# A change to a kernel

A Trainium2 kernel in raw Bass. Each change is traced through the code before it is run; then its result is given, and at the end why.

## The inputs

From the reference program:

~~~python
kernel_name = 'mk_sandwich_d1_jaxref_r4_6e304d'
~~~

The reference program's inputs, by name, type and shape:

~~~text
L0_attn_x: float32 [8, 1024, 256]
L0_attn_norm_w: float32 [256]
L0_attn_in_proj_w: float32 [256, 1024]
L0_attn_conv_w: float32 [512, 1, 4]
L0_attn_conv_b: float32 [512]
L0_attn_A_log: float32 [512, 16]
L0_attn_D: float32 [512]
L0_attn_x_proj_w: float32 [512, 33]
L0_attn_dt_proj_w: float32 [1, 512]
L0_attn_dt_proj_b: float32 [512]
L0_attn_out_proj_w: float32 [512, 256]
L0_ffn_gate_weight: float32 [16, 256]
L0_ffn_e_bias: float32 [16]
L0_ffn_gate_proj: float32 [16, 128, 256]
L0_ffn_up_proj: float32 [16, 128, 256]
L0_ffn_down_proj: float32 [16, 256, 128]
~~~

## The kernel

This version passes the check below. Parts that the changes do not touch are left out, as marked.

~~~python
from contextlib import ExitStack
import numpy as np
import concourse.bass as bass
from concourse import mybir
F32 = mybir.dt.float32
I32 = mybir.dt.int32
ALU = mybir.AluOpType
ACT = mybir.ActivationFunctionType
AX = mybir.AxisListType
P = 128
BATCH, SEQ, DM = (8, 1024, 256)
DI, NS, TAPS = (512, 16, 4)
NE, NG, DE, TOPK, TOPG = (16, 4, 128, 4, 2)
CH = 512
TB = CH // P
KM = DM // P
MT = DI // P
HALVES = SEQ // CH
NC = BATCH * HALVES
SG = 4
CB = P // SG
NSIG = NS // SG
NBETA = P // CB
GPC = MT * NSIG
NGRP = NC * GPC
HIST = TAPS - 1
NH, NTH, NWD = (3, 3, 4)
DVE_CONV = (0, 1)
PE_CONV = (2, 3)
MOFF = 10
LN_EPS, RMS_EPS = (1e-05, 1e-06)
RSQRT_MAGIC = float(1597463007)
assert NSIG == 4 and NBETA == 4 and MT == 4 and NE == GPC and KM == 2 and TB == 4
FILLS = ['b2', 'k2', 'r0', 'r1', 'b3', 'k3', 'z0', 'xp', 'x0', 'x1', 'rt', 'db', 'z1', 'ct', 'z2', 'z3', 'xT0', 'xT1', 'b0', 'b1']
E_FILLS = ('xT0', 'xT1', 'b0', 'b1')
P_FILLS = ('r0', 'r1', 'x0', 'x1', 'rt', 'ct')
FREED_BY = dict(xT0='xT0', xT1='xT1', b0='tap0', b1='tap1', b2='raw2', b3='raw3', k2='tap2', k3='tap3', z0='z0', z1='z1', z2='z2', z3='z3', xp='xd', db='dt', r0='rev0', r1='rev1', x0='x2T0', x1='x2T1', rt='sig', ct='cmT')
def in_e(p):
    return 0 <= p + 2 < NC
def in_f(p):
    return 0 <= p + 1 < NC
def in_p(p):
    return 0 <= p - 1 < NC
def fills_of(p):
    return [f for f in FILLS if (in_e(p) if f in E_FILLS else in_p(p) if f in P_FILLS else in_f(p))]
FILL_NO = {pf: k for k, pf in enumerate([(p, f) for p in range(-2, NC + 1) for f in fills_of(p)])}
FILL_AT = {k: pf for pf, k in FILL_NO.items()}
def rsqrt_names(tag):
    return [f'{tag}_half', f'{tag}_guess'] + [f'{tag}_{s}{n}' for n in range(3) for s in ('a', 'b', 'y')]
class Steps:
    def __init__(self, sem, names):
        self.sem, self.names, self.per = (sem, names, len(names))
        assert len(set(names)) == len(names)
    def at(self, c, name):
        return c * self.per + self.names.index(name) + 1
def sandwich_kernel(nc, x, w_in, w_out, w_gu, w_dn, w_x, w_rt, cols, alog, ebias, consts, sel_dt, out):
    with ExitStack() as ctx:
        def sb(name, shape, dt=F32):
            return ctx.enter_context(nc.sbuf_tensor(name, shape, dt))
        def pb(name):
            return ctx.enter_context(nc.psum_tensor(name, [P, 512], F32))
        def sem(name):
            return ctx.enter_context(nc.semaphore(name))
        def scratch(name, shape):
            return nc.dram_tensor(name, shape, F32, kind='Internal').ap()
# ... lines 66 to 68 left out
        cm_d = scratch('cm_d', (NC * NE, CH))
        def tokens(t, c):
            return t.rearrange('(c b p) h -> c p b h', b=TB, p=P)[c]
        def channels(t, c):
            return t.rearrange('(c m p) t -> c p m t', m=MT, p=P)[c]
# ... lines 74 to 80 left out
        A = sb('A', [P, GPC * NBETA])
# ... lines 82 to 92 left out
        not_first = Cst[:, P + CB + NG * NG:P + CB + NG * NG + TB * NE]
        to_y = Cst[:, P + CB + NG * NG + TB * NE:]
        xin = sb('xin', [P, TB, DM])
        DX = sb('DX', [P, MT, CH])
        flat = DX[:, :, :].rearrange('p m t -> p (m t)')
        rn = flat[:, 0:TB * DM].rearrange('p (b h) -> p b h', b=TB)
        xT = sb('xT', [P, KM, CH])
        R = flat[:, 0:8 * TB * NE].rearrange('p (k e) -> p k e', k=8)
        my = sb('my', [P, TB, DM])[:, :, :]
        xd = sb('xd', [2 * NS + 1, CH])
        cmT = sb('cmT', [NE, CH])
        XB = sb('XB', [P, MT, HIST + CH])
        dt = XB[:, :, HIST:HIST + CH]
        XC = sb('XC', [P, 2, MT, CH])
        SZ = sb('SZ', [P, 2, MT, CH])
        ln1 = sb('ln1', [P, NC, 2, TB])
        e_s = sb('e_s', [P, 3, TB])
        e_nb = sb('e_nb', [P, TB])
        dtr = sb('dtr', [P, 2, NBETA, CH])
        dxr = sb('dxr', [P, 2, NBETA, CH])
# ... lines 113 to 116 left out
        x1 = sb('x1', [P, 2, TB, DM])
        x2T = sb('x2T', [P, 2, KM, CH])
        p_s = sb('p_s', [P, 3, TB])
        b_s = sb('b_s', [P, 3, TB])
# ... lines 121 to 132 left out
        MY = [pb('MY0'), pb('MY1')]
        e_dve = Steps(sem('e_dve'), ['w1', 'w2', 'rs', 'nbs', 'nbr'])
        n_dve = Steps(sem('n_dve'), rsqrt_names('r'))
        e_act = Steps(sem('e_act'), ['sum', 'nm', 'sq', 'xr'])
        f_act = Steps(sem('f_act'), ['xT0', 'xT1', 'raw0', 'tap0', 'raw1', 'tap1', 'raw2', 'tap2', 'raw3', 'tap3', 'z0', 'silu_x', 'xd', 'dt', 'z1', 'z2', 'z3', 'silu_z'])
        f_dve = Steps(sem('f_dve'), [f'c{k}{m}' for m in DVE_CONV for k in range(HIST)] + ['hist', 'dx'])
        fp_full = sem('fp_full')
        s_u, s_dA, s_h, s_keep, s_c, s_y, y_gate = (sem(k) for k in ('s_u', 's_dA', 's_h', 's_keep', 's_c', 's_y', 'y_gate'))
        route = ['den', 'score', 'sfc', 'ps', 't1', 't2', 'gs', 'ggt', 'geq', 'gq', 'ga', 'gr', 'gm', 'tmp', 'top', 'gt', 'eq', 'ng', 'cs', 'cn', 'ok', 'sel', 'w', 'ws', 'we', 'wr', 'comb']
        p_dve = Steps(sem('p_dve'), ['w1', 'nb', 'x1', 'Bw1'] + rsqrt_names('q') + ['Bnb'] + route)
        p_act = Steps(sem('p_act'), ['xn0', 'xn1', 'rev0', 'rev1', 'nm', 'sq', 'ro', 'sum2', 'nm2', 'sq2', 'x2', 'x2T0', 'x2T1', 'sig', 'cmT'])
        m_g, m_u, m_d, m_th, m_v, m_w, m_a = (sem(k) for k in ('m_g', 'm_u', 'm_d', 'm_th', 'm_v', 'm_w', 'm_a'))
        z_act = Steps(sem('z_act'), ['my', 'nm', 'sq', 'zn'])
        z_dve = Steps(sem('z_dve'), ['w1'] + rsqrt_names('r') + ['nb', 'out'])
        ld_w, ld_w2, w_act, w_dve = (sem(k) for k in ('ld_w', 'ld_w2', 'w_act', 'w_dve'))
        ld_xin = sem('ld_xin')
        ld_x = [sem(f'ld_x{k}') for k in range(2)]
        ld_dt = [sem(f'ld_dt{k}') for k in range(2)]
        ld_dx = [sem(f'ld_dx{k}') for k in range(4)]
        ld_B = [sem(f'ld_B{s}') for s in range(NSIG)]
        ld_C = [sem(f'ld_C{s}') for s in range(NSIG)]
        ld_cm = [sem(f'ld_cm{k}') for k in range(2)]
        ld_wd = [sem(f'ld_wd{k}') for k in range(NWD)]
        st_dt, st_dx, st_xd, st_cm = (sem(k) for k in ('st_dt', 'st_dx', 'st_xd', 'st_cm'))
        st_out = [sem(f'st_out{k}') for k in range(2)]
        block = ctx.enter_context(nc.Block())
        early = [(Cst, consts), (Cols, cols), (Win, w_in), (A, alog), (Wx, w_x), (SelDt, sel_dt)]
        late = [(Wout, w_out), (Wrt, w_rt), (Ebias, ebias), (Wgu, w_gu)]
        def filled(p, f):
            return FILL_NO[p, f] + 1
        def expert_at(G):
            q = G - GPC - MOFF
            return q if 0 <= q < NC * NE else None
        def groups():
            for p in range(-2, NC + 2):
                for g in range(GPC):
                    yield (p, g, p * GPC + g)
        @block.sync
        def _(sp):
            def load_weights(lot, done):
                for t, src in lot:
                    sp.dma_start(t[tuple((slice(None) for _ in src.shape))], src).then_inc(done, 16)
            def load_xin(c):
                if c > 0:
                    sp.wait_ge(fp_full, filled(c - 3, 'xT1'))
                sp.dma_start(xin[:, :, :], tokens(x, c)).then_inc(ld_xin, 16)
            def load_dt(M):
                if M % MT == 0:
                    sp.wait_ge(st_dt, 16 * (M // MT + 1))
                if M >= 2:
                    sp.wait_ge(s_dA, (M - 1) * NSIG * NBETA)
                src = dt_d.rearrange('(M c b) t -> M c (b t)', b=NBETA, c=CB)[M]
                sp.dma_start(dtr[:, M % 2, :, :].rearrange('p b t -> p (b t)'), src.unsqueeze(1).broadcast_to([CB, SG, NBETA * CH])).then_inc(ld_dt[M % 2], 16)
            def load_dx(M, k):
                if M % MT == 0:
                    sp.wait_ge(st_dx, 16 * (M // MT + 1))
                if M >= 2:
                    sp.wait_ge(s_u, (M - 1) * NSIG)
                src = dx_d.rearrange('(M c k b) t -> M k c (b t)', k=2, b=2, c=CB)[M, k]
                sp.dma_start(dxr[:, M % 2, 2 * k:2 * k + 2, :].rearrange('p b t -> p (b t)'), src.unsqueeze(1).broadcast_to([CB, SG, 2 * CH])).then_inc(ld_dx[2 * (M % 2) + k], 16)
            def load_B(c, s):
                if s == 0:
                    sp.wait_ge(st_xd, 16 * (c + 1))
                if c > 0:
                    sp.wait_ge(s_u, c * GPC - NSIG + s + 1)
                src = bc_d.rearrange('(c k s g) t -> c k s g t', c=NC, k=2, s=NSIG)[c, 0, s]
                sp.dma_start(Bb[:, s, :], src.unsqueeze(0).broadcast_to([CB, SG, CH])).then_inc(ld_B[s], 16)
            def load_C(c, s):
                if c > 0:
                    sp.wait_ge(s_c, c * GPC - NSIG + s + 1)
                src = bc_d.rearrange('(c k s g) t -> c k s g t', c=NC, k=2, s=NSIG)[c, 1, s]
                sp.dma_start(Cb[:, s, :], src.unsqueeze(0).broadcast_to([CB, SG, CH])).then_inc(ld_C[s], 16)
            def load_cm(q):
                if q % NE == 0:
                    sp.wait_ge(st_cm, 16 * (q // NE + 1))
                if q >= 2:
                    sp.wait_ge(m_a, q - 1)
                sp.dma_start(cmb[:, q % 2, :], cm_d[q].partition_broadcast(P)).then_inc(ld_cm[q % 2], 16)
            def load_wd(q):
                if q >= NWD:
                    sp.wait_ge(m_d, q - NWD + 1)
                sp.dma_start(Wdn[:, q % NWD, :], w_dn[:, q % NE, :]).then_inc(ld_wd[q % NWD], 16)
            load_xin(0)
            load_weights(early, ld_w)
            for p, g, G in groups():
# ... lines 218 to 224 left out
                if in_f(p):
                    if g == 8:
                        sp.wait_ge(f_act.sem, f_act.at(c, 'xd'))
                        sp.dma_start(bc_d.rearrange('(c r) t -> c r t', c=NC)[c], xd[0:2 * NS, :]).then_inc(st_xd, 16)
                    if g == 10:
                        sp.wait_ge(f_act.sem, f_act.at(c, 'dt'))
# ... lines 231 to 234 left out
                if in_p(p) and g == 10:
                    sp.wait_ge(p_act.sem, p_act.at(p - 1, 'cmT'))
                    sp.dma_start(cm_d.rearrange('(c e) t -> c e t', c=NC)[p - 1], cmT[:, :]).then_inc(st_cm, 16)
                if 0 <= p < NC:
                    M = p * MT
                    if g in (4, 8):
                        load_dt(M + g // NSIG + 1)
                        load_dx(M + g // NSIG + 1, 0)
                        load_dx(M + g // NSIG + 1, 1)
                    if g in (0, 1):
                        load_C(p, g + 2)
                if in_f(p) and g >= 12:
                    load_B(c, g - 12)
                if g == 14 and 0 <= p - 2 < NC:
                    sp.wait_ge(z_dve.sem, z_dve.at(p - 2, 'out'))
                    sp.dma_start(tokens(out, p - 2), x1[:, p % 2, :, :]).then_inc(st_out[p % 2], 16)
                if g == 1 and 0 < p + 2 < NC:
                    load_xin(p + 2)
                if in_f(p) and g == 13:
                    load_dt(c * MT)
                    load_dx(c * MT, 0)
                    load_dx(c * MT, 1)
                if in_f(p) and g == 14:
                    load_C(c, 0)
                if g == 15:
                    if 0 <= p < NC:
                        if p >= 2:
                            sp.wait_ge(st_out[p % 2], 16 * (p // 2))
                        sp.dma_start(x1[:, p % 2, :, :], tokens(x, p)).then_inc(ld_x[p % 2], 16)
                    if in_f(p):
                        load_C(c, 1)
                if 0 <= p < NC and g == 0:
                    load_dt(p * MT + 1)
                    load_dx(p * MT + 1, 0)
                    load_dx(p * MT + 1, 1)
                if p == 0 and g == 2:
                    load_weights(late, ld_w2)
            for k in range(2):
                sp.wait_ge(st_out[k], 16 * (NC // 2))
        @block.tensor
        def _(pe):
            pe.wait_ge(ld_w, 16 * len(early))
            pe.wait_ge(w_dve, 2)
            def bank_free(p, f):
                k = FILL_NO[p, f]
                if k > 0:
                    p0, f0 = FILL_AT[k - 1]
                    if f0 in P_FILLS:
                        pe.wait_ge(p_act.sem, p_act.at(p0 - 1, FREED_BY[f0]))
                    else:
                        pe.wait_ge(f_act.sem, f_act.at(p0 + (2 if f0 in E_FILLS else 1), FREED_BY[f0]))
            def e_turn(p, q):
                c = p + 2
                bank_free(p, f'xT{q}')
                if q == 0:
                    pe.wait_ge(e_act.sem, e_act.at(c, 'xr'))
                for b in range(TB):
                    mm = pe.transpose(FP[:, b * P:(b + 1) * P], xin[:, b, q * P:(q + 1) * P], ident)
                mm.then_inc(fp_full, 1)
            def f_in(p, f):
                c = p + (2 if f in E_FILLS else 1)
                bank_free(p, f)
                if f == 'b0':
                    pe.wait_ge(f_act.sem, f_act.at(c, 'xT1'))
                c0 = (int(f[1]) + (MT if f[0] == 'z' else 0)) * P
                for q in range(KM):
                    mm = pe.matmul(FP[:, :], Win[:, q, c0:c0 + P], xT[:, q, :], start=q == 0, stop=q == KM - 1)
                mm.then_inc(fp_full, 1)
            def f_conv(p, m):
                c = p + 1
                bank_free(p, f'k{m}')
                pe.wait_ge(f_act.sem, f_act.at(c, f'raw{m}'))
                if m == PE_CONV[0] and c > 0:
                    pe.wait_ge(f_dve.sem, f_dve.at(c - 1, 'hist'))
                for k in range(TAPS):
                    mm = pe.matmul(FP[:, :], Kdiag[:, PE_CONV.index(m) * TAPS + k, :], XB[:, m, k:k + CH], start=k == 0, stop=k == TAPS - 1)
                mm.then_inc(fp_full, 1)
            def f_x(p):
                c = p + 1
                bank_free(p, 'xp')
                pe.wait_ge(f_act.sem, f_act.at(c, 'silu_x'))
                for m in range(MT):
                    mm = pe.matmul(FP[0:2 * NS + 1, :], Wx[:, m, :], XC[:, c % 2, m, :], start=m == 0, stop=m == MT - 1)
                mm.then_inc(fp_full, 1)
            def f_dt(p):
                c = p + 1
                bank_free(p, 'db')
                pe.wait_ge(f_act.sem, f_act.at(c, 'xd'))
                pe.matmul(FP[:, :], SelDt[:, :], xd[:, :], start=True, stop=True).then_inc(fp_full, 1)
            def p_out(p, k):
                c = p - 1
                bank_free(p, f'r{k}')
                if k == 0:
                    pe.wait_ge(p_act.sem, p_act.at(c, 'xn1'))
                    pe.wait_ge(y_gate, (c + 1) * MT)
                for b in (2 * k, 2 * k + 1):
# ... lines 331 to 335 left out
            def p_turn(p, q):
                c = p - 1
                bank_free(p, f'x{q}')
                if q == 0:
                    pe.wait_ge(p_act.sem, p_act.at(c, 'x2'))
                for b in range(TB):
                    mm = pe.transpose(FP[:, b * P:(b + 1) * P], rn[:, b, q * P:(q + 1) * P], ident)
                mm.then_inc(fp_full, 1)
            def p_route(p):
                c = p - 1
                bank_free(p, 'rt')
                pe.wait_ge(p_act.sem, p_act.at(c, 'x2T1'))
                for b in range(TB):
                    for q in range(KM):
                        mm = pe.matmul(FP[:, b * NE:(b + 1) * NE], x2T[:, c % 2, q, b * P:(b + 1) * P], Wrt[:, q, :], start=q == 0, stop=q == KM - 1)
                mm.then_inc(fp_full, 1)
            def p_comb(p):
                c = p - 1
                bank_free(p, 'ct')
                pe.wait_ge(p_dve.sem, p_dve.at(c, 'comb'))
                for b in range(TB):
                    mm = pe.transpose(FP[0:NE, b * P:(b + 1) * P], comb[:, b * NE:(b + 1) * NE], ident)
                mm.then_inc(fp_full, 1)
            def gate(q):
                c, e = divmod(q, NE)
                if e == 0:
                    pe.wait_ge(p_act.sem, p_act.at(c, 'x2T1'))
                if q >= 1:
                    pe.wait_ge(m_v, q)
                for k in range(KM):
                    mm = pe.matmul(Gp[:, :], Wgu[:, k, e, 0:DE], x2T[:, c % 2, k, :], start=k == 0, stop=k == KM - 1)
                mm.then_inc(m_g, 1)
            def up(q):
                c, e = divmod(q, NE)
                if q >= 1:
                    pe.wait_ge(m_w, q)
                for k in range(KM):
                    mm = pe.matmul(Up[:, :], Wgu[:, k, e, DE:2 * DE], x2T[:, c % 2, k, :], start=k == 0, stop=k == KM - 1)
                mm.then_inc(m_u, 1)
            def down(q):
                c, e = divmod(q, NE)
                pe.wait_ge(m_a, q + 1)
                pe.wait_ge(ld_wd[q % NWD], 16 * (q // NWD + 1))
                if e == 0 and c > 0:
                    pe.wait_ge(z_act.sem, z_act.at(c - 1, 'my'))
                for b in range(TB):
                    mm = pe.matmul(MY[b // 2][:, (b % 2) * DM:(b % 2 + 1) * DM], th[:, q % NTH, b * P:(b + 1) * P], Wdn[:, q % NWD, :], start=e == 0 and b % 2 == 0, stop=e == NE - 1 and b % 2 == 1)
                mm.then_inc(m_d, 1)
# ... lines 384 to 394 left out
            for p, g, G in groups():
                F, R_ = (in_f(p), in_p(p))
# ... lines 397 to 435 left out
        def _(act):
# ... lines 437 to 439 left out
            def decay(h):
                G, beta = divmod(h, NBETA)
                M = G // NSIG
                if h % (NSIG * NBETA) == 0:
                    act.wait_ge(ld_dt[M % 2], 16 * (M // 2 + 1))
                if h >= 2:
                    act.wait_ge(s_h, h - 1)
                k = h % (GPC * NBETA)
                act.activation(dA[h % 2][:, :], dtr[:, M % 2, beta, :], ACT.Exp, scale=A[:, k:k + 1]).then_inc(s_dA, 1)
            def tanh(q):
                act.wait_ge(m_g, q + 1)
                if q >= NTH:
                    act.wait_ge(m_d, q - NTH + 1)
                act.activation(th[:, q % NTH, :], Gp[:, :], ACT.Tanh, scale=0.5).then_inc(m_th, 1)
            def sums(x, s):
                for b in range(TB):
                    ins = act.activation(x[:, b, :], x[:, b, :], ACT.Copy, accum_out=s[:, 0, b:b + 1])
                return ins
            def squares(x, s, steps, c, n, waste):
                act.wait_ge(steps.sem, steps.at(c, n))
                act.activation(s[:, 2, :], s[:, 0, :], ACT.Copy, scale=-1.0 / DM).then_inc(steps.sem, 1)
                act.wait_ge(steps.sem, steps.at(c, n) + 1)
                for b in range(TB):
                    ins = act.activation(waste[b], x[:, b, :], ACT.Square, bias=s[:, 2, b:b + 1], accum_out=s[:, 1, b:b + 1])
                return ins
            dx_half = [flat[:, (TB + b) * DM:(TB + b + 1) * DM] for b in range(TB)]
            xb_half = [XB[:, b // 2, HIST + b % 2 * DM:HIST + (b % 2 + 1) * DM] for b in range(TB)]
            def e_sums(c):
                act.wait_ge(ld_xin, 16 * (c + 1))
                sums(xin, e_s).then_inc(e_act.sem, 1)
            def e_squares(c):
                if c >= 2:
                    act.wait_ge(st_dx, 16 * min(c - 1, NC))
                squares(xin, e_s, e_act, c, 'sum', dx_half).then_inc(e_act.sem, 1)
            def e_norm(c):
                act.wait_ge(e_dve.sem, e_dve.at(c, 'nbr'))
                for b in range(TB):
                    ins = act.activation(xin[:, b, :], xin[:, b, :], ACT.Identity, scale=ep_w[:, 1, 2 * TB + b:2 * TB + b + 1], bias=e_nb[:, b:b + 1])
                ins.then_inc(e_act.sem, 1)
            def e_xT(p, q):
                act.wait_ge(fp_full, filled(p, f'xT{q}'))
                act.activation(xT[:, q, :], FP[:, :], ACT.Copy).then_inc(f_act.sem, 1)
            def f_b(p, m):
                c = p + (2 if m in DVE_CONV else 1)
                act.wait_ge(fp_full, filled(p, f'b{m}'))
                if m == 0 and c > 0:
                    act.wait_ge(f_dve.sem, f_dve.at(c - 1, 'dx'))
                    act.wait_ge(st_dt, 16 * c)
                act.activation(XB[:, m, HIST:], FP[:, :], ACT.Copy).then_inc(f_act.sem, 1)
                if m in DVE_CONV:
                    if c >= 2:
                        act.wait_ge(s_y, (c - 2) * GPC + m * NSIG + 1)
                    act.activation(XC[:, c % 2, m, :], FP[:, :], ACT.Identity, scale=conv_w[:, m, HIST:HIST + 1], bias=conv_b[:, m:m + 1]).then_inc(f_act.sem, 1)
            def f_tap(p, m):
                c = p + 1
                act.wait_ge(fp_full, filled(p, f'k{m}'))
                if c >= 2:
                    act.wait_ge(s_y, (c - 2) * GPC + m * NSIG + 1)
                act.activation(XC[:, c % 2, m, :], FP[:, :], ACT.Identity, bias=conv_b[:, m:m + 1]).then_inc(f_act.sem, 1)
            def f_z(p, m):
                c = p + 1
                act.wait_ge(fp_full, filled(p, f'z{m}'))
                act.activation(SZ[:, c % 2, m, :], FP[:, :], ACT.Copy).then_inc(f_act.sem, 1)
            def f_silu(p):
                c = p + 1
                act.wait_ge(f_dve.sem, f_dve.at(c, f'c{HIST - 1}{DVE_CONV[-1]}'))
                act.wait_ge(f_act.sem, f_act.at(c, f'tap{PE_CONV[-1]}'))
                act.activation(XC[:, c % 2, :, :], XC[:, c % 2, :, :], ACT.Silu).then_inc(f_act.sem, 1)
            def f_silu_z(p):
                c = p + 1
                act.wait_ge(f_act.sem, f_act.at(c, 'z3'))
                act.activation(SZ[:, c % 2, :, :], SZ[:, c % 2, :, :], ACT.Silu).then_inc(f_act.sem, 1)
            def f_xd(p):
                c = p + 1
                act.wait_ge(fp_full, filled(p, 'xp'))
                if c > 0:
                    act.wait_ge(st_xd, 16 * c)
                act.activation(xd[:, :], FP[0:2 * NS + 1, :], ACT.Copy).then_inc(f_act.sem, 1)
            def f_softplus(p):
                c = p + 1
                act.wait_ge(fp_full, filled(p, 'db'))
                act.wait_ge(f_dve.sem, f_dve.at(c, 'hist'))
                for m in range(MT):
                    ins = act.activation(dt[:, m, :], FP[:, :], ACT.Softplus, scale=dt_w[:, m:m + 1], bias=dt_b[:, m:m + 1])
                ins.then_inc(f_act.sem, 1)
            def keep_ends(G):
                k = G % GPC * NBETA
                act.wait_ge(s_h, (G + 1) * NBETA)
                act.activation(carry[:, k:k + NBETA], hs[:, G % NH, :, CH - 1], ACT.Copy).then_inc(s_keep, 1)
            def p_xn(p, k):
                c = p - 1
                if k == 0:
                    act.wait_ge(ld_x[c % 2], 16 * (c // 2 + 1))
                    act.wait_ge(e_dve.sem, e_dve.at(c, 'nbr'))
                    act.wait_ge(st_dx, 16 * min(p + 1, NC))
                for b in (2 * k, 2 * k + 1):
                    ins = act.activation(rn[:, b, :], x1[:, c % 2, b, :], ACT.Identity, scale=ln1[:, c, 0, b:b + 1], bias=ln1[:, c, 1, b:b + 1])
                ins.then_inc(p_act.sem, 1)
            def p_rev(p, k):
                act.wait_ge(fp_full, filled(p, f'r{k}'))
                for b in (2 * k, 2 * k + 1):
                    ins = act.activation(rn[:, b, :], FP[:, b % 2 * DM:(b % 2 + 1) * DM], ACT.Copy, accum_out=p_s[:, 0, b:b + 1])
                ins.then_inc(p_act.sem, 1)
            def p_squares(p):
                act.wait_ge(e_act.sem, e_act.at(min(p + 2, NC - 1), 'sq'))
                squares(rn, p_s, p_act, p - 1, 'rev1', dx_half).then_inc(p_act.sem, 1)
            def p_sums2(p):
                act.wait_ge(p_dve.sem, p_dve.at(p - 1, 'x1'))
                sums(x1[:, (p - 1) % 2, :, :], b_s).then_inc(p_act.sem, 1)
            def p_squares2(p):
                squares(x1[:, (p - 1) % 2, :, :], b_s, p_act, p - 1, 'sum2', dx_half).then_inc(p_act.sem, 1)
            def p_ro(p):
                c = p - 1
                act.wait_ge(p_dve.sem, p_dve.at(c, 'nb'))
                for b in range(TB):
                    ins = act.activation(rn[:, b, :], rn[:, b, :], ACT.Identity, scale=ep_w[:, 1, b:b + 1], bias=p_nb[:, b:b + 1])
                ins.then_inc(p_act.sem, 1)
            def p_x2(p):
                c = p - 1
                act.wait_ge(p_dve.sem, p_dve.at(c, 'Bnb'))
                for b in range(TB):
                    ins = act.activation(rn[:, b, :], x1[:, c % 2, b, :], ACT.Identity, scale=p_w[:, 1, b:b + 1], bias=p_nb[:, b:b + 1])
                ins.then_inc(p_act.sem, 1)
            def p_x2T(p, k):
                c = p - 1
                act.wait_ge(fp_full, filled(p, f'x{k}'))
                if k == 0 and c >= 2:
                    act.wait_ge(m_u, (c - 1) * NE)
                act.activation(x2T[:, c % 2, k, :], FP[:, :], ACT.Copy).then_inc(p_act.sem, 1)
            def p_sig(p):
                c = p - 1
                act.wait_ge(fp_full, filled(p, 'rt'))
                act.activation(R[:, 0, :], FP[:, 0:TB * NE], ACT.Exp, scale=-1.0).then_inc(p_act.sem, 1)
            def p_cmT(p):
                act.wait_ge(fp_full, filled(p, 'ct'))
                if p >= 2:
                    act.wait_ge(st_cm, 16 * (p - 1))
                act.activation(cmT[:, :], FP[0:NE, :], ACT.Copy).then_inc(p_act.sem, 1)
            def z_my(c):
                p = c + 2
                act.wait_ge(m_d, (c + 1) * NE)
                if c > 0:
                    act.wait_ge(z_dve.sem, z_dve.at(c - 1, 'out'))
                for b in range(TB):
                    ins = act.activation(my[:, b, :], MY[b // 2][:, b % 2 * DM:(b % 2 + 1) * DM], ACT.Copy, accum_out=z_s[:, 0, b:b + 1])
                ins.then_inc(z_act.sem, 1)
            def z_squares(c):
                act.wait_ge(st_dt, 16 * min(c + 4, NC))
                act.wait_ge(f_dve.sem, f_dve.at(min(c + 3, NC - 1), 'dx'))
                squares(my, z_s, z_act, c, 'my', xb_half).then_inc(z_act.sem, 1)
            def z_norm(c):
                act.wait_ge(z_dve.sem, z_dve.at(c, 'nb'))
                for b in range(TB):
                    ins = act.activation(my[:, b, :], my[:, b, :], ACT.Identity, scale=z_w[:, 1, b:b + 1], bias=z_nb[:, b:b + 1])
                ins.then_inc(z_act.sem, 1)
            for p, g, G in groups():
                F, R_ = (in_f(p), in_p(p))
# ... lines 597 to 659 left out
                    e_xT(p, 0)
                if in_e(p) and g in (14, 15):
                    f_b(p, g - 14)
        @block.gpsimd
        def _(pool):
            def weigh(q):
                pool.wait_ge(m_w, q + 1)
                pool.wait_ge(ld_cm[q % 2], 16 * (q // 2 + 1))
                pool.tensor_tensor(th[:, q % NTH, :], th[:, q % NTH, :], cmb[:, q % 2, :], ALU.mult).then_inc(m_a, 1)
            def read_out(G):
                c, m, s = (G // GPC, G // NSIG % MT, G % NSIG)
                if m == 0:
                    pool.wait_ge(ld_C[s], 16 * (c + 1))
                if c % HALVES < HALVES - 1:
                    pool.wait_ge(s_keep, c // HALVES * GPC + G % GPC + 1)
                else:
                    pool.wait_ge(s_h, (G + 1) * NBETA)
                pool.tensor_tensor(hs[:, G % NH, :, :], hs[:, G % NH, :, :], Cb[:, s, :].unsqueeze(1).broadcast_to([P, NBETA, CH]), ALU.mult).then_inc(s_c, 1)
            for p, g, G in groups():
                if 0 <= G < NGRP:
                    pool.wait_ge(s_u, G + 1)
                q = expert_at(G - 2)
                if q is not None:
                    weigh(q)
                if 0 <= G - 1 < NGRP:
                    read_out(G - 1)
        @block.vector
        def _(dve):
            dve.wait_ge(ld_w, 16 * len(early))
            for q in range(KM):
                dve.tensor_scalar(Win[:, q, :], Win[:, q, :], norm_w[:, q:q + 1], None, ALU.mult)
# ... lines 691 to 696 left out
            dve.wait_ge(w_act, 1)
            dve.tensor_scalar(A[:, :], A[:, :], -1.0, None, ALU.mult).then_inc(w_dve, 1)
            dve.wait_ge(w_dve, 2)
            def newton(steps, c, tag, w):
                v, y, a = (w[:, 0, :], w[:, 1, :], w[:, 2, :])
                dve.tensor_scalar(a.bitcast(I32), v.bitcast(I32), 1, None, ALU.logical_shift_right).then_inc(steps.sem, 1)
                dve.wait_ge(steps.sem, steps.at(c, f'{tag}_half'))
                dve.tensor_scalar(y.bitcast(I32), a.bitcast(I32), -1.0, RSQRT_MAGIC, ALU.mult, ALU.add).then_inc(steps.sem, 1)
                for n in range(3):
                    dve.wait_ge(steps.sem, steps.at(c, f'{tag}_guess' if n == 0 else f'{tag}_y{n - 1}'))
                    dve.scalar_tensor_tensor(out=a, in0=y, scalar=-0.5, in1=y, op0=ALU.mult, op1=ALU.mult).then_inc(steps.sem, 1)
                    dve.wait_ge(steps.sem, steps.at(c, f'{tag}_a{n}'))
                    dve.tensor_tensor(a, a, v, ALU.mult).then_inc(steps.sem, 1)
                    dve.wait_ge(steps.sem, steps.at(c, f'{tag}_b{n}'))
                    dve.scalar_tensor_tensor(out=y, in0=a, scalar=1.5, in1=y, op0=ALU.add, op1=ALU.mult).then_inc(steps.sem, 1)
                dve.wait_ge(steps.sem, steps.at(c, f'{tag}_y2'))
            def variance(steps, s, w):
                dve.tensor_scalar(w[:, 0, 0:TB], s[:, 1, :], 1.0 / DM, LN_EPS, ALU.mult, ALU.add).then_inc(steps.sem, 1)
            def shift(steps, nb, s, w):
                dve.tensor_tensor(nb[:, :], s[:, 2, :], w[:, 1, 0:TB], ALU.mult).then_inc(steps.sem, 1)
            def e_var(c):
                dve.wait_ge(e_act.sem, e_act.at(c, 'sq'))
                if c > 0:
                    dve.wait_ge(e_act.sem, e_act.at(c - 1, 'xr'))
                dve.tensor_scalar(ep_w[:, 0, TB:2 * TB], e_s[:, 1, :], 1.0 / DM, LN_EPS, ALU.mult, ALU.add).then_inc(e_dve.sem, 1)
                dve.tensor_scalar(ep_w[:, 0, 2 * TB:3 * TB], e_s[:, 1, :], (1.0 + RMS_EPS) / DM, LN_EPS * RMS_EPS, ALU.mult, ALU.add).then_inc(e_dve.sem, 1)
            def e_scale(c):
                rs, rr = (ep_w[:, 1, k * TB:(k + 1) * TB] for k in (1, 2))
                dve.tensor_scalar(ln1[:, c, 0, :], rs, 1.0, None, ALU.mult).then_inc(e_dve.sem, 1)
                dve.tensor_tensor(ln1[:, c, 1, :], e_s[:, 2, :], rs, ALU.mult).then_inc(e_dve.sem, 1)
                dve.tensor_tensor(e_nb[:, :], e_s[:, 2, :], rr, ALU.mult).then_inc(e_dve.sem, 1)
            def ep_newton(k, c0, c1):
                newton(n_dve, k, 'r', ep_w[:, :, c0:c1])
            def conv(p, m):
                c = p + 1
                dve.wait_ge(f_act.sem, f_act.at(c, f'tap{m}'))
                if m == DVE_CONV[0] and c > 0:
                    dve.wait_ge(f_dve.sem, f_dve.at(c - 1, 'hist'))
                xc = XC[:, c % 2, m, :]
                for k in range(HIST):
                    if k > 0:
                        dve.wait_ge(f_dve.sem, f_dve.at(c, f'c{k - 1}{m}'))
                    dve.scalar_tensor_tensor(out=xc, in0=XB[:, m, k:k + CH], scalar=conv_w[:, m, k:k + 1], in1=xc, op0=ALU.mult, op1=ALU.add).then_inc(f_dve.sem, 1)
            def keep_history(p):
                c = p + 1
                dve.wait_ge(f_dve.sem, f_dve.at(c, f'c{HIST - 1}{DVE_CONV[-1]}'))
                dve.wait_ge(fp_full, filled(p, f'k{PE_CONV[-1]}'))
                if c % HALVES < HALVES - 1:
                    dve.tensor_scalar(XB[:, :, 0:HIST], XB[:, :, CH:CH + HIST], 1.0, None, ALU.mult).then_inc(f_dve.sem, 1)
                else:
                    dve.memset(XB[:, :, 0:HIST], 0.0).then_inc(f_dve.sem, 1)
            def f_dx(p):
                c = p + 1
                dve.wait_ge(f_act.sem, f_act.at(c, 'dt'))
                if in_p(p):
                    dve.wait_ge(p_dve.sem, p_dve.at(p - 1, 'comb'))
                dve.tensor_tensor(DX[:, :, :], dt, XC[:, c % 2, :, :], ALU.mult).then_inc(f_dve.sem, 1)
            def inputs(G):
                c, M, s = (G // GPC, G // NSIG, G % NSIG)
                if s == 0:
                    for k in range(2):
                        dve.wait_ge(ld_dx[2 * (M % 2) + k], 16 * (M // 2 + 1))
                if M % MT == 0:
                    dve.wait_ge(ld_B[s], 16 * (c + 1))
                if G >= NH:
                    dve.wait_ge(s_y, G - NH + 1)
                dve.tensor_tensor(hs[:, G % NH, :, :], dxr[:, M % 2, :, :], Bb[:, s, :].unsqueeze(1).broadcast_to([P, NBETA, CH]), ALU.mult).then_inc(s_u, 1)
            def scan(G, beta):
                c, h = (G // GPC, G * NBETA + beta)
                k = G % GPC * NBETA + beta
                if beta == 0:
                    dve.wait_ge(s_u, G + 1)
                first = 0.0
                if c % HALVES:
                    if beta == 0:
                        dve.wait_ge(s_keep, c // HALVES * GPC + G % GPC + 1)
                    first = carry[:, k:k + 1]
                dve.wait_ge(s_dA, h + 1)
                hv = hs[:, G % NH, beta, :]
                dve.tensor_tensor_scan(hv, dA[h % 2][:, :], hv, first, ALU.mult, ALU.add).then_inc(s_h, 1)
            def y_out(G):
                c, m = (G // GPC, G // NSIG % MT)
                dve.wait_ge(s_y, G + 1)
                if m == 0:
                    dve.wait_ge(f_act.sem, f_act.at(c, 'silu_z'))
                dve.tensor_tensor(SZ[:, c % 2, m, :], Y[:, :], SZ[:, c % 2, m, :], ALU.mult).then_inc(y_gate, 1)
            def p_var(p):
                dve.wait_ge(p_act.sem, p_act.at(p - 1, 'sq'))
                variance(p_dve, p_s, ep_w)
            def p_scale(p):
                shift(p_dve, p_nb, p_s, ep_w)
            def p_x1(p):
                c = p - 1
                dve.wait_ge(p_act.sem, p_act.at(c, 'ro'))
                dve.tensor_tensor(x1[:, c % 2, :, :], rn, x1[:, c % 2, :, :], ALU.add).then_inc(p_dve.sem, 1)
            def p_scale2(p):
                c = p - 1
                dve.wait_ge(p_act.sem, p_act.at(c, 'sq2'))
                variance(p_dve, b_s, p_w)
                dve.wait_ge(p_dve.sem, p_dve.at(c, 'Bw1'))
                newton(p_dve, c, 'q', p_w)
                shift(p_dve, p_nb, b_s, p_w)
            NGB = TB * NG
            den, score, sfc, tmp, eq, gt, cs, misc = (R[:, k, :] for k in range(8))
# ... lines 801 to 815 left out
            def route_groups(p):
                c = p - 1
                def done(name):
                    dve.wait_ge(p_dve.sem, p_dve.at(c, name))
                dve.wait_ge(p_act.sem, p_act.at(c, 'sig'))
                dve.tensor_scalar(den, den, 1.0, None, ALU.add).then_inc(p_dve.sem, 1)
                done('den')
                dve.reciprocal(score, den).then_inc(p_dve.sem, 1)
                done('score')
                dve.tensor_tensor(sfc, score, Ebias[:, :], ALU.add).then_inc(p_dve.sem, 1)
                done('sfc')
                dve.tensor_tensor(hi, q4[:, :, 0:2], q4[:, :, 2:4], ALU.max)
                dve.tensor_tensor(pair, q4[:, :, 0:2], q4[:, :, 2:4], ALU.add).then_inc(p_dve.sem, 1)
                done('ps')
                dve.tensor_tensor(ta, hi[:, :, 0], hi[:, :, 1], ALU.add).then_inc(p_dve.sem, 1)
                dve.tensor_tensor(tb, pair[:, :, 0], pair[:, :, 1], ALU.max).then_inc(p_dve.sem, 1)
                done('t2')
# ... lines 833 to 838 left out
                done('gq')
                dve.tensor_tensor(gg, gg, ge, ALU.add).then_inc(p_dve.sem, 1)
                done('ga')
                dve.tensor_reduce(gr, misc.rearrange('p (g j) -> p g j', j=NG), AX.X, ALU.add).then_inc(p_dve.sem, 1)
                done('gr')
                dve.tensor_scalar(gm, gr, float(TOPG), None, ALU.is_lt).then_inc(p_dve.sem, 1)
            def route_experts(p):
                c = p - 1
                def done(name):
                    dve.wait_ge(p_dve.sem, p_dve.at(c, name))
# ... lines 849 to 851 left out
                for b in range(TB):
                    ins = dve.max(top8[:, b, :], tmp[:, b * NE:(b + 1) * NE])
                ins.then_inc(p_dve.sem, 1)
                done('top')
                dve.tensor_tensor(per_b(gt), per_b(tmp), wide(fourth), ALU.is_gt).then_inc(p_dve.sem, 1)
                dve.tensor_tensor(per_b(eq), per_b(tmp), wide(fourth), ALU.is_equal).then_inc(p_dve.sem, 1)
                done('eq')
                dve.tensor_reduce(ng, per_b(gt), AX.X, ALU.add).then_inc(p_dve.sem, 1)
                dve.tensor_tensor_scan(cs, not_first, eq, 0.0, ALU.mult, ALU.add).then_inc(p_dve.sem, 1)
                done('cs')
                dve.tensor_tensor(per_b(cs), per_b(cs), wide(ng), ALU.add).then_inc(p_dve.sem, 1)
                done('cn')
                dve.scalar_tensor_tensor(out=eq, in0=cs, scalar=TOPK + 0.5, in1=eq, op0=ALU.is_lt, op1=ALU.mult).then_inc(p_dve.sem, 1)
                done('ok')
                dve.tensor_tensor(sel, gt, eq, ALU.add).then_inc(p_dve.sem, 1)
                done('sel')
                dve.tensor_tensor(sel, sel, score, ALU.mult).then_inc(p_dve.sem, 1)
                done('w')
                dve.tensor_reduce(ws, per_b(sel), AX.X, ALU.add).then_inc(p_dve.sem, 1)
                done('ws')
                dve.tensor_scalar(ws, ws, 1e-20, None, ALU.add).then_inc(p_dve.sem, 1)
                done('we')
                dve.reciprocal(wr, ws).then_inc(p_dve.sem, 1)
# ... lines 875 to 878 left out
            def expert_gate(q):
                dve.wait_ge(m_th, q + 1)
                dve.scalar_tensor_tensor(out=th[:, q % NTH, :], in0=th[:, q % NTH, :], scalar=1.0, in1=Gp[:, :], op0=ALU.add, op1=ALU.mult).then_inc(m_v, 1)
            def expert_up(q):
                dve.wait_ge(m_u, q + 1)
                dve.wait_ge(m_v, q + 1)
                dve.tensor_tensor(th[:, q % NTH, :], Up[:, :], th[:, q % NTH, :], ALU.mult).then_inc(m_w, 1)
            def z_scale(c):
                dve.wait_ge(z_act.sem, z_act.at(c, 'sq'))
                variance(z_dve, z_s, z_w)
                dve.wait_ge(z_dve.sem, z_dve.at(c, 'w1'))
                newton(z_dve, c, 'r', z_w)
                shift(z_dve, z_nb, z_s, z_w)
            def z_out(c):
                dve.wait_ge(z_act.sem, z_act.at(c, 'zn'))
                dve.tensor_tensor(x1[:, c % 2, :, :], my, x1[:, c % 2, :, :], ALU.add).then_inc(z_dve.sem, 1)
            for p, g, G in groups():
                F, R_ = (in_f(p), in_p(p))
                S = 0 <= p < NC
                q = expert_at(G - 1)
                if q is not None:
                    expert_gate(q)
                if S:
                    scan(G, 0)
                if q is not None:
                    expert_up(q)
                if S:
                    for beta in range(1, NBETA):
                        scan(G, beta)
                if g != 9 and G % NSIG == 1 and 0 <= G - 2 < NGRP:
                    y_out(G - 2)
                if R_ and g == 5:
                    p_x1(p)
                if F and g in (2, 3):
                    conv(p, g - 2)
                if g == 4 and (R_ or 0 <= p + 2 < NC):
                    c0, c1 = (0 if R_ else TB, 3 * TB if 0 <= p + 2 < NC else TB)
                    if 0 <= p + 2 < NC:
                        e_var(p + 2)
                    if R_:
                        p_var(p)
                        dve.wait_ge(p_dve.sem, p_dve.at(p - 1, 'w1'))
                    if 0 <= p + 2 < NC:
                        dve.wait_ge(e_dve.sem, e_dve.at(p + 2, 'w2'))
# ... lines 923 to 931 left out
                    route_experts(p)
                if g == 9 and 0 <= G - 2 < NGRP:
                    y_out(G - 2)
                if g == 12 and 0 <= p - 2 < NC:
                    z_scale(p - 2)
                if F and g == 7:
                    keep_history(p)
                if F and g == 10:
                    f_dx(p)
                if g == 13 and 0 <= p - 2 < NC:
                    z_out(p - 2)
                if 0 <= G + 1 < NGRP:
                    inputs(G + 1)
def kernel(**inputs):
    import concourse.bacc as bacc
    from concourse.bass_utils import run_bass_kernel_spmd
    g = {k.removeprefix('L0_'): np.asarray(v) for k, v in inputs.items()}
    tiles = lambda a: np.ascontiguousarray(a.reshape(-1, P, *a.shape[1:]).swapaxes(0, 1))
    eye = np.eye(P, dtype=np.float32)
    order = list(range(1, 2 * NS + 1)) + [0]
    gate = g['ffn_gate_proj'].transpose(2, 0, 1)
    up = g['ffn_up_proj'].transpose(2, 0, 1)
    alog = g['attn_A_log'].reshape(MT, CB, NBETA, NSIG, SG).transpose(1, 4, 0, 3, 2).reshape(P, GPC * NBETA)
    col = lambda a: tiles(a.reshape(DI, 1))[:, :, 0]
    conv = tiles(g['attn_conv_w'].reshape(DI, TAPS)).reshape(P, MT * TAPS)
    j_ = np.arange(NG)
    y_order = np.arange(P).reshape(CB, NBETA).T.reshape(-1)
    all_y = (np.arange(MT)[:, None] * P + y_order[None, :]).reshape(-1)
    w_in = np.concatenate([g['attn_in_proj_w'][:, :DI], g['attn_in_proj_w'][:, DI:][:, all_y]], axis=1)
    w_out = g['attn_out_proj_w'][all_y]
    before_g = (j_[None, :] < j_[:, None]).astype(np.float32).reshape(1, -1)
    not_first = np.tile((np.arange(NE) > 0).astype(np.float32), TB).reshape(1, -1)
    sel_dt = np.zeros((2 * NS + 1, P), np.float32)
    sel_dt[2 * NS] = 1.0
    arrays = dict(x=np.ascontiguousarray(g['attn_x'].reshape(BATCH * SEQ, DM)), w_in=tiles(w_in), w_out=tiles(w_out), w_gu=tiles(np.concatenate([gate, up], axis=2)), w_dn=np.ascontiguousarray(g['ffn_down_proj'].transpose(2, 0, 1)), w_x=tiles(g['attn_x_proj_w'][:, order]), w_rt=tiles(np.ascontiguousarray(g['ffn_gate_weight'].T)), cols=np.concatenate([conv, col(g['attn_conv_b']), col(g['attn_dt_proj_w']), col(g['attn_dt_proj_b']), col(g['attn_D']), tiles(g['attn_norm_w'].reshape(DM, 1))[:, :, 0]], axis=1), alog=alog, ebias=np.broadcast_to(np.tile(g['ffn_e_bias'], TB), (P, TB * NE)), consts=np.concatenate([eye, np.repeat(np.eye(CB, dtype=np.float32), SG, axis=0), np.broadcast_to(before_g, (P, NG * NG)), np.broadcast_to(not_first, (P, TB * NE)), eye[:, y_order]], axis=1), sel_dt=sel_dt)
    nc = bacc.Bacc('TRN2', target_bir_lowering=False, num_devices=1, dynamic_dma_scratch_size=1024)
    feed, args = ({}, [])
    for name, a in arrays.items():
        a = np.ascontiguousarray(a)
        feed[f'in_{name}'] = a
        args.append(nc.dram_tensor(f'in_{name}', a.shape, mybir.dt.from_np(a.dtype), kind='ExternalInput').ap())
    o = nc.dram_tensor('out_0', (BATCH * SEQ, DM), F32, kind='ExternalOutput').ap()
    sandwich_kernel(nc, *args, o)
    r = run_bass_kernel_spmd(nc, [feed], core_ids=[0])
    return r.results[0]['out_0'].reshape(BATCH, SEQ, DM)
~~~

## The check

Each version is built for the chip and then run in the instruction-level simulator with its race detector on. The run must end, and the outputs must be finite and agree with the reference within bounds. A version can fail by a data race, a semaphore race, a deadlock, NaN or inf, wrong values, a read of memory that it has not written, or a refusal by the build. The simulator fills memory that was never written with NaN and refuses most reads of bytes that still belong to an earlier tile.

## Change 1, to the kernel above

~~~diff
--- before.py
+++ after.py
@@ -139,11 +139,11 @@
         fp_full = sem('fp_full')
         s_u, s_dA, s_h, s_keep, s_c, s_y, y_gate = (sem(k) for k in ('s_u', 's_dA', 's_h', 's_keep', 's_c', 's_y', 'y_gate'))
         route = ['den', 'score', 'sfc', 'ps', 't1', 't2', 'gs', 'ggt', 'geq', 'gq', 'ga', 'gr', 'gm', 'tmp', 'top', 'gt', 'eq', 'ng', 'cs', 'cn', 'ok', 'sel', 'w', 'ws', 'we', 'wr', 'comb']
-        p_dve = Steps(sem('p_dve'), ['w1', 'nb', 'x1', 'Bw1'] + rsqrt_names('q') + ['Bnb'] + route)
+        p_dve = Steps(sem('p_dve'), ['w1', 'nb', 'Bw1'] + rsqrt_names('q') + ['Bnb'] + route)
         p_act = Steps(sem('p_act'), ['xn0', 'xn1', 'rev0', 'rev1', 'nm', 'sq', 'ro', 'sum2', 'nm2', 'sq2', 'x2', 'x2T0', 'x2T1', 'sig', 'cmT'])
         m_g, m_u, m_d, m_th, m_v, m_w, m_a = (sem(k) for k in ('m_g', 'm_u', 'm_d', 'm_th', 'm_v', 'm_w', 'm_a'))
         z_act = Steps(sem('z_act'), ['my', 'nm', 'sq', 'zn'])
-        z_dve = Steps(sem('z_dve'), ['w1'] + rsqrt_names('r') + ['nb', 'out'])
+        z_dve = Steps(sem('z_dve'), ['w1'] + rsqrt_names('r') + ['nb'])
         ld_w, ld_w2, w_act, w_dve = (sem(k) for k in ('ld_w', 'ld_w2', 'w_act', 'w_dve'))
         ld_xin = sem('ld_xin')
         ld_x = [sem(f'ld_x{k}') for k in range(2)]
@@ -155,6 +155,7 @@
         ld_wd = [sem(f'ld_wd{k}') for k in range(NWD)]
         st_dt, st_dx, st_xd, st_cm = (sem(k) for k in ('st_dt', 'st_dx', 'st_xd', 'st_cm'))
         st_out = [sem(f'st_out{k}') for k in range(2)]
+        x1_sum, out_sum = (sem('x1_sum'), sem('out_sum'))
         block = ctx.enter_context(nc.Block())
         early = [(Cst, consts), (Cols, cols), (Win, w_in), (A, alog), (Wx, w_x), (SelDt, sel_dt)]
         late = [(Wout, w_out), (Wrt, w_rt), (Ebias, ebias), (Wgu, w_gu)]
@@ -245,9 +246,9 @@
                         load_C(p, g + 2)
                 if in_f(p) and g >= 12:
                     load_B(c, g - 12)
-                if g == 14 and 0 <= p - 2 < NC:
-                    sp.wait_ge(z_dve.sem, z_dve.at(p - 2, 'out'))
-                    sp.dma_start(tokens(out, p - 2), x1[:, p % 2, :, :]).then_inc(st_out[p % 2], 16)
+                if in_p(p) and g == 7:
+                    sp.wait_ge(x1_sum, 16 * p)
+                    sp.dma_start(tokens(out, p - 1), x1[:, (p - 1) % 2, :, :]).then_inc(st_out[(p - 1) % 2], 16)
                 if g == 1 and 0 < p + 2 < NC:
                     load_xin(p + 2)
                 if in_f(p) and g == 13:
@@ -260,6 +261,7 @@
                     if 0 <= p < NC:
                         if p >= 2:
                             sp.wait_ge(st_out[p % 2], 16 * (p // 2))
+                            sp.wait_ge(p_act.sem, p_act.at(p - 2, 'x2'))
                         sp.dma_start(x1[:, p % 2, :, :], tokens(x, p)).then_inc(ld_x[p % 2], 16)
                     if in_f(p):
                         load_C(c, 1)
@@ -271,6 +273,7 @@
                     load_weights(late, ld_w2)
             for k in range(2):
                 sp.wait_ge(st_out[k], 16 * (NC // 2))
+            sp.wait_ge(out_sum, 16 * NC)
         @block.tensor
         def _(pe):
             pe.wait_ge(ld_w, 16 * len(early))
@@ -544,7 +547,7 @@
                 act.wait_ge(e_act.sem, e_act.at(min(p + 2, NC - 1), 'sq'))
                 squares(rn, p_s, p_act, p - 1, 'rev1', dx_half).then_inc(p_act.sem, 1)
             def p_sums2(p):
-                act.wait_ge(p_dve.sem, p_dve.at(p - 1, 'x1'))
+                act.wait_ge(x1_sum, 16 * p)
                 sums(x1[:, (p - 1) % 2, :, :], b_s).then_inc(p_act.sem, 1)
             def p_squares2(p):
                 squares(x1[:, (p - 1) % 2, :, :], b_s, p_act, p - 1, 'sum2', dx_half).then_inc(p_act.sem, 1)
@@ -579,7 +582,7 @@
                 p = c + 2
                 act.wait_ge(m_d, (c + 1) * NE)
                 if c > 0:
-                    act.wait_ge(z_dve.sem, z_dve.at(c - 1, 'out'))
+                    act.wait_ge(out_sum, 16 * c)
                 for b in range(TB):
                     ins = act.activation(my[:, b, :], MY[b // 2][:, b % 2 * DM:(b % 2 + 1) * DM], ACT.Copy, accum_out=z_s[:, 0, b:b + 1])
                 ins.then_inc(z_act.sem, 1)
@@ -666,6 +669,14 @@
                 pool.wait_ge(m_w, q + 1)
                 pool.wait_ge(ld_cm[q % 2], 16 * (q // 2 + 1))
                 pool.tensor_tensor(th[:, q % NTH, :], th[:, q % NTH, :], cmb[:, q % 2, :], ALU.mult).then_inc(m_a, 1)
+            def add_x1(c):
+                pool.wait_ge(p_act.sem, p_act.at(c, 'ro'))
+                pool.wait_ge(ld_x[c % 2], 16 * (c // 2 + 1))
+                pool.dma_start(x1[:, c % 2, :, :], rn, accum_op=ALU.add).then_inc(x1_sum, 16)
+            def add_out(c):
+                pool.wait_ge(z_act.sem, z_act.at(c, 'zn'))
+                pool.wait_ge(st_out[c % 2], 16 * (c // 2 + 1))
+                pool.dma_start(tokens(out, c), my, accum_op=ALU.add).then_inc(out_sum, 16)
             def read_out(G):
                 c, m, s = (G // GPC, G // NSIG % MT, G % NSIG)
                 if m == 0:
@@ -678,6 +689,10 @@
             for p, g, G in groups():
                 if 0 <= G < NGRP:
                     pool.wait_ge(s_u, G + 1)
+                if in_p(p) and g == 5:
+                    add_x1(p - 1)
+                if g == 13 and 0 <= p - 2 < NC:
+                    add_out(p - 2)
                 q = expert_at(G - 2)
                 if q is not None:
                     weigh(q)
@@ -785,10 +800,6 @@
                 variance(p_dve, p_s, ep_w)
             def p_scale(p):
                 shift(p_dve, p_nb, p_s, ep_w)
-            def p_x1(p):
-                c = p - 1
-                dve.wait_ge(p_act.sem, p_act.at(c, 'ro'))
-                dve.tensor_tensor(x1[:, c % 2, :, :], rn, x1[:, c % 2, :, :], ALU.add).then_inc(p_dve.sem, 1)
             def p_scale2(p):
                 c = p - 1
                 dve.wait_ge(p_act.sem, p_act.at(c, 'sq2'))
@@ -889,9 +900,6 @@
                 dve.wait_ge(z_dve.sem, z_dve.at(c, 'w1'))
                 newton(z_dve, c, 'r', z_w)
                 shift(z_dve, z_nb, z_s, z_w)
-            def z_out(c):
-                dve.wait_ge(z_act.sem, z_act.at(c, 'zn'))
-                dve.tensor_tensor(x1[:, c % 2, :, :], my, x1[:, c % 2, :, :], ALU.add).then_inc(z_dve.sem, 1)
             for p, g, G in groups():
                 F, R_ = (in_f(p), in_p(p))
                 S = 0 <= p < NC
@@ -907,8 +915,6 @@
                         scan(G, beta)
                 if g != 9 and G % NSIG == 1 and 0 <= G - 2 < NGRP:
                     y_out(G - 2)
-                if R_ and g == 5:
-                    p_x1(p)
                 if F and g in (2, 3):
                     conv(p, g - 2)
                 if g == 4 and (R_ or 0 <= p + 2 < NC):
@@ -938,8 +944,6 @@
                     keep_history(p)
                 if F and g == 10:
                     f_dx(p)
-                if g == 13 and 0 <= p - 2 < NC:
-                    z_out(p - 2)
                 if 0 <= G + 1 < NGRP:
                     inputs(G + 1)
 def kernel(**inputs):
~~~

### Trace

1. Hunks, in order.
 - `p_dve` loses `'x1'` and `z_dve` loses `'out'`, so `at()` values shift. New semaphores are `x1_sum` and `out_sum`.
 - SP: the store to `out` moves from g 14 for chunk p-2 to g 7 for chunk p-1, behind `x1_sum` ≥ 16p. The load of `x1` gains a wait on `p_act` `'x2'`. The tail waits for `out_sum`.
 - ACT: `p_sums2` waits for `x1_sum`, and `z_my` waits for `out_sum`.
 - Pool: `add_x1` accumulates `rn` into `x1[:, c % 2]`, and `add_out` accumulates `my` into `tokens(out, c)`. They run at g 5 and g 13.
 - DVE: `p_x1` and `z_out` go, with their waits on `'ro'` and `'zn'`.

2. Does the step arithmetic stay consistent? The DVE increments for one chunk are `w1`, `nb`, `Bw1`, the eleven of `rsqrt_names('q')`, `Bnb`, then the route. One name and one increment left together. `z_dve` is now `w1`, eleven, `nb`: 13 names. The printed waits name only remaining steps. The counts agree.

3. Are the new operands legal? `rn` is `[P, TB, DM]` = [128, 4, 256] F32, as is `x1[:, c % 2, :, :]`. `my` has that shape too, and `tokens(out, c)` is [128, 4, 256] in DRAM. Partitions come from dim 0 in SBUF. The Trainium skill's DMA page ties accumulate during DMA to the GpSimd queue, and `pool.dma_start` uses it. Every destination element is named once. No dtype cast occurs.

4. Can increments of two DMAs mix in `x1_sum`? With NC = 16, c = 0 gives 16 in pass 1, c = 7 gives 128 in pass 8, and c = 15 gives 256 in pass 16. `add_x1(c + 1)` needs `'ro'` of c+1, which ACT reaches only after `p_sums2` has waited for 16(c+1). The DMAs are serial. For `out_sum`, `add_out(c + 1)` needs `'zn'` of c+1, and that follows `z_my(c + 1)`, which waits for 16(c+1). Also serial. The final 16·16 = 256 covers c = 15 at p = 17.

5. Can `st_out[c % 2]` be met by a later store? `add_out(0)` runs in pass 2 at g 13 and needs 16. The next store on that semaphore is chunk 2 in pass 3, g 7, behind `x1_sum` ≥ 48. Pool issues that addition at pass 3, g 5, after `add_out(0)` passed its waits. `ld_x[c % 2]` is also serial: the load of chunk c+2 waits for `'x2'` of c, which follows `add_x1(c)`.

6. Is each DMA source held long enough? `rn` is next overwritten by `p_x2`, behind `Bnb`, behind `sq2`, behind `sum2`, behind `x1_sum`. The waste of `p_squares2` is `dx_half`, columns 1024 to 2047 of `flat`, while `rn` is 0 to 1023. `my` is next written by `z_my`, which waits for `out_sum`. The DRAM accumulate waits for the plain store of the same chunk. Each is closed by those waits.

7. Can Pool's wait at g 5 close a cycle? At p = 1, g = 5, Pool has done `read_out(19)` in its g 4 trip. DVE used to wait for the same `'ro'` at g 5 before `inputs(G + 1)`, so ACT reached `'ro'` without s_u of G+1. New is that `weigh` and `read_out(20)` wait behind it. The DVE scan of G = 21 needs no y beyond group 18 through its slot, and the `decay` of G = 21 needs only s_h. ACT's issue order is left out, so nothing stronger is claimable; printed waits show no cycle.

8. Which waits vanished with the DVE blocks? The `'ro'` wait protected nothing further: `p_scale2` waits for `sq2`, later on the same counter, before writing `p_nb`. `z_scale(c + 1)` waits for `z_act` `sq` of c+1, later than `zn` of c, before touching `z_w` and `z_nb`. Both close.

9. The reload of the x1 slot: chunk 2 at p = 2, g 15 waits for `st_out[0]` ≥ 16 and `p_act.at(0, 'x2')`. That covers the store's read and ACT's last read. Closed.

10. Who touches `x1[:, (p - 1) % 2]` between the accumulate and `x2`? SP, released by `sp.wait_ge(x1_sum, 16 * p)`, reads it in the store. ACT, released by `act.wait_ge(x1_sum, 16 * p)`, calls `sums(x1[:, (p - 1) % 2, :, :], b_s)`. Its body is `act.activation(x[:, b, :], x[:, b, :], ACT.Copy, accum_out=...)`: the output is the input tile itself. So this is a write of all 4·256 columns of the slot, not merely a read. Is the store ordered against it?

11. Take p = 1. The store reads slot 0 after `x1_sum` ≥ 16; `p_sums2(1)` writes slot 0 after the same 16. ACT has no printed wait for `st_out[0]` in `p_sums2`. SP has no wait for `p_act` `'sum2'` at g 7. SP's earlier printed waits in this pass are `load_xin` at g 1, and at g 4 `load_dt(6)` with `s_dA` ≥ 80 and `load_dx(6, ·)` with `s_u` ≥ 20. None waits for `sum2`. Formerly the store waited for `z_dve` `'out'`, a pass later, long after `sum2`.

12. Could lines 218 to 224 of SP close it? They are left out. An expert wait cannot imply it at p = 1, g = 7: `expert_at(23)` is 23 - 16 - 10 = -3, and experts start at G = 26. ACT's placement of `p_sums2` is left out; the common release that is printed is `x1_sum`. The same pair recurs at p = 8 (slot 1, value 128) and p = 16 (slot 1, value 256).

13. Would values differ? The Copy writes back the F32 values it read, so the stored numbers may well be right. The accesses still overlap in bytes, one is a write, and the race detector is on.

14. Weighing: the accumulate DMAs, counters and buffer reuse hold. The fault is the DMA read of `x1` for `out` against ACT's in-place write in `p_sums2`, unordered from pass 1 onward. A deadlock through Pool's new wait is only a remote possibility. The forecast is a data race on `x1`.

Verdict before the run: it fails with a data race (chance of passing: 7 in 100).

### Result

The version was refused by the build.

~~~text
ValueError: This dma_start needs 65 read and 33 write descriptors per DMA engine (16 in use): one per contiguous run of the last dimension (two reads per run, because it accumulates), plus one for the semaphore. On the nc.gpsimd queue each engine's descriptor ring holds 63 (dynamic_dma_scratch_size / 16 - 1). Split it into several dma_starts, or make the runs longer. Too many descriptors (out, then in_) for APs out_0 and my with shapes [128, 4, 256] and [128, 4, 256]; aps [[256, 128], [32768, 4], [1, 256]] and [[1024, 128], [256, 4], [1, 256]]
  line 978, in kernel: sandwich_kernel(nc, *args, o)
  line 666, in sandwich_kernel: @block.gpsimd
  line 695, in _: add_out(p - 2)
  line 679, in add_out: pool.dma_start(tokens(out, c), my, accum_op=ALU.add).then_inc(out_sum, 16)
~~~

## Trying a fix

The message concerns `add_out`. `tokens(out, c)` jumps 32768 elements between blocks, so `[128, 4, 256]` has 512 runs, 32 on each of 16 engines. Accumulation needs 2·32 + 1 = 65 reads and 32 + 1 = 33 writes. With `dynamic_dma_scratch_size=1024` the ring holds 1024/16 - 1 = 63. The added `add_out` line set this off; step 3 never counted descriptors. Two DMAs of two blocks need 33 reads and 17 writes each, and every `out_sum` wait must then count 32 per chunk. The earlier `add_x1` call was not refused. Steps 10 to 12 also hold: the store reads `x1` while `p_sums2` copies onto it. Sending that discarded copy to `rn`, already consumed once `x1_sum` arrives, removes the write without holding SP.

~~~diff
--- before.py
+++ after.py
@@ -274,5 +274,5 @@
             for k in range(2):
                 sp.wait_ge(st_out[k], 16 * (NC // 2))
-            sp.wait_ge(out_sum, 16 * NC)
+            sp.wait_ge(out_sum, 32 * NC)
         @block.tensor
         def _(pe):
@@ -549,5 +549,7 @@
             def p_sums2(p):
                 act.wait_ge(x1_sum, 16 * p)
-                sums(x1[:, (p - 1) % 2, :, :], b_s).then_inc(p_act.sem, 1)
+                for b in range(TB):
+                    ins = act.activation(rn[:, b, :], x1[:, (p - 1) % 2, b, :], ACT.Copy, accum_out=b_s[:, 0, b:b + 1])
+                ins.then_inc(p_act.sem, 1)
             def p_squares2(p):
                 squares(x1[:, (p - 1) % 2, :, :], b_s, p_act, p - 1, 'sum2', dx_half).then_inc(p_act.sem, 1)
@@ -583,5 +585,5 @@
                 act.wait_ge(m_d, (c + 1) * NE)
                 if c > 0:
-                    act.wait_ge(out_sum, 16 * c)
+                    act.wait_ge(out_sum, 32 * c)
                 for b in range(TB):
                     ins = act.activation(my[:, b, :], MY[b // 2][:, b % 2 * DM:(b % 2 + 1) * DM], ACT.Copy, accum_out=z_s[:, 0, b:b + 1])
@@ -677,5 +679,6 @@
                 pool.wait_ge(z_act.sem, z_act.at(c, 'zn'))
                 pool.wait_ge(st_out[c % 2], 16 * (c // 2 + 1))
-                pool.dma_start(tokens(out, c), my, accum_op=ALU.add).then_inc(out_sum, 16)
+                for k in range(2):
+                    pool.dma_start(tokens(out, c)[:, 2 * k:2 * k + 2, :], my[:, 2 * k:2 * k + 2, :], accum_op=ALU.add).then_inc(out_sum, 16)
             def read_out(G):
                 c, m, s = (G // GPC, G // NSIG % MT, G % NSIG)
~~~

Each half stays below 63 descriptors, and both waits on `out_sum` cover the full 32 increments of every chunk. The halves name disjoint blocks. `p_sums2` now only reads `x1`, as the store does; its writes to `rn` follow the accumulate's completion and precede `p_x2` through `sum2`, `sq2` and `Bnb`. Remaining risks are two DMAs queued on one ring, a left-out use of `rn`, and a cycle through the Pool waits. None shows in the printed order, so passing is likely. Chance of passing: 82 in 100.

The patched version passed the check.

The run confirms the build accepts both halves of `add_out` and the check finds nothing else; the patched version was not run on a chip. The patch cures the refusal for the check and keeps both accumulations on Pool, adding no wait. It gives up the single DMA per chunk for `out`. The move of the copy to `rn` was not tested alone, so the run does not prove that the race of steps 10 to 12 would have been reported.

## Why change 1 failed

The rule comes from the message: each contiguous run costs an accumulating DMA one write and two read descriptors, one more of each kind serves the semaphore, and an engine's count of either kind must fit its ring on the `gpsimd` queue.

Before the change, the printed lines issued no DMA from Pool. DVE added in SBUF and SP stored the sum.

For `x1` the rule is that a DMA's read and an engine's write of the same bytes need an order even where the values written are unchanged. The later store, behind `'out'`, used to give it.

On a chip. The build refuses this version, so no program exists and nothing reaches a chip.

The trace in hindsight. Step 3 went wrong. It passed `add_out` on shape, partition rule, queue and dtype, and assumed that a legal accumulate also fits. The `tokens` rearrangement and `dynamic_dma_scratch_size=1024` are both printed. The Trainium skill's page on hangs names too many descriptors on the Pool queue, and its DMA page gives one descriptor per contiguous run. The doubled reads and the ring formula come from the message. Step 14 repeats the slip: it says that the accumulate DMAs hold and forecasts a data race, but the build refused `add_out` before anything ran.

Steps 10 to 13 describe a separate fault, which the refusal kept from being run. It rests on left-out lines too: the printed waits give no order between the store and `p_sums2`, but lines 218 to 224 of SP and most of ACT's issue order are not shown. The patched version lacks it, because `p_sums2` now only reads `x1`.

Step 11's list of SP waits is incomplete. It omits those at g 0 and g 1: `load_dt(5)` with `s_dA` ≥ 64, `load_dx(5, ·)` with `s_u` ≥ 16, and the `s_c` waits of `load_C`. None of them waits for `'sum2'`.

To carry over. When a change puts a DMA on the `gpsimd` queue, count the contiguous runs per engine on the more broken side, double the reads if it accumulates, add one, and compare with `dynamic_dma_scratch_size / 16 - 1` before tracing any ordering.
